# A change to a kernel

A Trainium2 kernel in raw Bass. Each change is traced through the code before it is run; then its result is given, and at the end why.

## The inputs

The reference program's inputs, by name, type and shape:

~~~text
x: float32 [4096, 128]
adj: float32 [4096, 4096]
L0_gnn_kernel: float32 [128, 128]
L0_gnn_bias: float32 [128]
L0_gnn_beta: float32 [4096]
L1_gnn_H_v: float32 [128, 1]
L2_gnn_W: float32 [128, 256]
L2_gnn_b: float32 [128]
L3_gnn_Wq: float32 [128, 128]
L3_gnn_bq: float32 [128]
L3_gnn_Wk: float32 [128, 128]
L3_gnn_bk: float32 [128]
L3_gnn_Wv: float32 [128, 128]
L3_gnn_bv: float32 [128]
L3_gnn_Ws: float32 [128, 128]
L3_gnn_bs: float32 [128]
L3_gnn_Wb: float32 [384, 1]
~~~

## The kernel

This version passes the check below. Parts that the changes do not touch are left out, as marked.

~~~python
from contextlib import ExitStack
import numpy as np
import concourse.bass as bass
from concourse import mybir
F32 = mybir.dt.float32
BF16 = mybir.dt.bfloat16
F16 = mybir.dt.float16
I32 = mybir.dt.int32
ALU = mybir.AluOpType
ACT = mybir.ActivationFunctionType
AX = mybir.AxisListType
P = 128
N = 4096
T = N // P
LEAD = 4
SPREAD = T - LEAD
NB = 8
BW = N // NB
TB = BW // P
# ... lines 20 to 23 left out
C = P // H
NC = N // P
# ... lines 26 to 32 stand in the diff
NBUF2 = 4
STEPS = -(-QUADS // TURN)
BEHIND = TURN + NBUF - 2
FLAT = QUADS + TURN + NBUF
ZERO_ROW = NB * P * T * TB
DB = 3
DT = DB * TB
FIXED = (T - DT) // NBUF2 - 1
PLAIN = T // NBUF - 1
EARLY = 4 * MQ
EACH = (DB * T - EARLY) // (FIXED * NBUF2)
# ... lines 44 to 50 stand in the diff
LOW = 0.1 * NEG
LAST_GROUPS = (0, 2 * TB, 4 * TB, T)
SCALE = float(np.float32(1.0) / np.float32(np.sqrt(C)))
def build(nc, x, adj_rows, k0, b0, beta, hv, w2, b2, wq, bq, wkvs, bkvs, wb, out, h1_table, h2_table, kv_table,
          adj_table, mask_table):
    ctx = ExitStack()
    with ctx:
        def sb(name, shape, dt=F32):
            return ctx.enter_context(nc.sbuf_tensor(name, shape, dt))
        def sem(name):
            return ctx.enter_context(nc.semaphore(name))
        x_sb = sb("x_sb", [P, T, P])
# ... lines 63 to 70 left out
        zeros = sb("zeros", [P, P])
# ... lines 72 to 94 left out
        iota_c = iota_s[:, 0:NC, :]
        iota_r = sb("iota_r", [P, T], F16)
# ... lines 97 to 102 stand in the diff
        pad_node = sb("pad_node", [P, 1])
        pad_row = sb("pad_row", [P, 1])
        from_node = sb("from_node", [P, 1])
        seen = sb("seen", [P, 2, TB, T])
# ... lines 107 to 115 stand in the diff
        chunk = sb("chunk", [P, TB, T], F16)
        present = sb("present", [P, 2, TB, NC])
        more = sb("more", [P, TB, NP])
# ... lines 119 to 122 left out
        bounds = sb("bounds", [P, T + 1], I32)
        step_at = sb("step_at", [P, STEPS])
        step_at2 = sb("step_at2", [P, MOST2])
        steps = sb("steps", [P, 2])
# ... lines 127 to 131 left out
        qval = sb("qval", [P, 3, 3])
# ... lines 133 to 141 stand in the diff
        selfterm = work[:, 16384:20480].rearrange("p (t f) -> p t f", t=T)
# ... lines 143 to 148 left out
        ag = work[:, 29568:30592].rearrange("p (h c n) -> p h c n", h=4, c=HALF)
# ... lines 150 to 152 left out
        ac = work[:, 0:NBUF * QW].rearrange("p (b c n) -> p b c n", b=NBUF, c=QC)
        hg1 = work[:, NBUF * QW:NBUF * QC * (2 * P + 1)].rearrange("p (b c f) -> p b c f", b=NBUF, c=QC)
        hg2 = work[:, 2048:4096].rearrange("p (b c f) -> p b c f", b=NBUF2, c=QC)
        kvg = work[:, 0:NBUF * 2 * QW].rearrange("p (b c f) -> p b c f", b=NBUF, c=QC)
# ... lines 157 to 178 left out
        xr = h_sb
# ... lines 180 to 185 left out
        iotas = sem("iotas")
# ... lines 187 to 189 left out
        flag_ready = sem("flag_ready")
# ... lines 191 to 202 left out
        link_s = sem("link_s")
# ... lines 204 to 212 stand in the diff
        qv_ready = sem("qv_ready")
        qv_done = sem("qv_done")
        tables_ready = sem("tables_ready")
        row_stored = [sem(f"row_stored{b}") for b in range(TB)]
        q_out = sem("q_out")
# ... lines 218 to 223 stand in the diff
        mean_done = sem("mean_done")
# ... lines 225 to 232 left out
        pv_done = {k: sem(f"pv_done{k}") for k in (1, 2, 3)}
# ... lines 234 to 238 left out
        mk_stored = [sem(f"mk_stored{b}") for b in range(2 * NBUF)]
# ... lines 240 to 256 left out
        block = ctx.enter_context(nc.Block())
# ... lines 258 to 282 left out
        link_ln = sem("link_ln")
# ... lines 284 to 291 stand in the diff
                return
            eng.wait_ge(s, value)
        def settle(eng):
            eng.nop(nofuse=True)
        def each_tile(eng, body, n=T):
# ... lines 297 to 301 left out
        def overlapped(eng, head, tail, lead=1, n=T):
# ... lines 303 to 315 left out
        def rows_of_before(k):
            return 4 * T * (k - 2) + 16 if k > 1 else 0
# ... lines 318 to 321 left out
        class Quad:
            def __init__(self, step, u, bufs=NBUF, per=None):
                self.per = per or (TURN if bufs == NBUF else bufs)
                self.bufs, self.u, self.b, self.q = bufs, u % self.per, u % bufs, self.per * step + u
                self.step = step + u // self.per if u // self.per else step
                self.turn = self.per // bufs * step + u // bufs
            def ahead(self, n):
                return Quad(self.step, self.u + n, self.bufs, self.per)
        def further_turns(eng):
            return eng.value_load(stepsi[0:1, 0:1], min_val=1, max_val=STEPS - PLAIN)
        def each_quad(eng, body, further=None):
# ... lines 333 to 340 left out
        def sparse_quads(eng, body, beside=None, between=None):
# ... lines 342 to 348 left out
            last = eng.value_load(stepsi[0:1, 1:2], min_val=FIXED + 1, max_val=MOST2)
# ... lines 350 to 358 left out
        def loads_of_layer_1(g, turns):
            return TURN // NBUF * turns + (1 if g.b < NBUF - 1 else 0)
        USES = PLAIN // 2 + 1
        def mask_buffer(g):
            return (g.q + NBUF) % (2 * NBUF) if isinstance(g.q, int) and g.q < NBUF * PLAIN else NBUF + g.u
        def unstaged(b):
# ... lines 365 to 387 stand in the diff
            def __call__(self, ins):
                self.n += 1
                assert self.n <= self.per
                ins.then_inc(self.s, 1)
                self.dve.wait_ge(self.s, self.base + self.n)
                settle(self.dve)
            def end(self):
                assert self.n == self.per, self.n
# ... lines 396 to 403 left out
        def _(sp):
            block_rows = adj_block
            sp.dma_start(x_sb[:, 0:LEAD, :], lead_rows(x)).then_inc(x_full[0], 16)
            sp.dma_start(x_sb[:, LEAD:T // 2, :], spread_rows(x)[:, 0:T // 2 - LEAD, :]).then_inc(x_full[0], 16)
            sp.dma_start(x_sb[:, T // 2:T, :], spread_rows(x)[:, T // 2 - LEAD:SPREAD, :]).then_inc(x_full[1], 16)
            with nc.allow_non_contiguous_dma(reason="small constants"):
                sp.dma_start(beta_sb[:, 0:LEAD], beta[0:LEAD * P].rearrange("(t p) -> p t", p=P)).then_inc(beta_full, 16)
                sp.dma_start(beta_sb[:, LEAD:T], beta[LEAD * P:N].rearrange("(p t) -> p t", t=SPREAD)).then_inc(beta_full, 16)
# ... lines 412 to 423 left out
            for j, (w, b) in enumerate(zip(wkvs, bkvs)):
                sp.dma_start(wkvs_sb[:, j * P:(j + 1) * P], w).then_inc(ld, 16)
# ... lines 426 to 438 stand in the diff
                    hi = min(width, lo + P)
                    with nc.allow_non_contiguous_dma(reason="a column of zeros"):
                        sp.dma_start(table[N:N + P, lo:hi], zeros[:, 0:hi - lo]).then_inc(pads, 16)
            def store_rows(k):
                table, row, ready = {2: (h2_table, None, post_done[2]),
                                     3: (kv_table, kvrow, post_done[3])}[k]
                with sp.Fori(0, T // TB) as i:
                    for b in range(TB):
                        sp.wait_ge(ready, TB * i + b + 1)
                        rows = table[0:N, :].rearrange("(p m) f -> p m f", p=P)[:, bass.ds(TB * i + b, 1), :]
                        got = h_sb[:, TB * i + b, :] if k == 2 else row[:, b, :]
                        sp.dma_start(rows.rearrange("p m f -> p (m f)"), got).then_inc(row_stored[b], 16)
            def adj_read(eng, k, q):
                if k == 3:
                    eng.wait_ge(s_read, H * q + 1)
                else:
                    s, n = {1: (lgT_ready, 1), 2: (pv_done[2], 2)}[k]
                    eng.wait_ge(s, q + n)
            def load_adj(k):
# ... lines 458 to 464 stand in the diff
                        t = quad_value(sp, quad_tile, q, T)
# ... lines 466 to 473 stand in the diff
                    b = mask_buffer(g)
                    sp.dma_start(mask_table[bass.ds(g.q * P, P), :], mk1[:, b, :]).then_inc(mk_stored[b], 16)
                def mask_stored(g):
                    if isinstance(g.q, int):
                        if g.q == 0:
                            return
                        sp.wait_ge(mk_stored[(g.q - 1 + NBUF) % (2 * NBUF)], 16 * ((g.q - 1) // (2 * NBUF) + 1))
                    else:
                        uses = g.turn - PLAIN + USES + (1 if g.u else 0)
                        sp.wait_ge(mk_stored[NBUF + (g.u - 1) % NBUF], 16 * uses)
                    settle(sp)
                    sp.sem_inc(mk_free, 1)
                def step(g):
                    adj_read(sp, k, g.q)
                    ahead = g.ahead(bufs - 1)
                    if k != 2 and not isinstance(ahead.q, int):
                        load_index(ahead)
# ... lines 491 to 499 stand in the diff
                    mask_stored(end)
                    sp.wait_ge(mk_ready, end.q + 3)
                    for n in range(NBUF - 1):
                        sp.dma_start(mask_table[bass.ds((end.q + n) * P, P), :], mk1[:, 0, :]).then_inc(mk_all, 16)
                    sp.wait_ge(mk_all, 16 * (NBUF - 1))
# ... lines 505 to 510 stand in the diff
                sp.wait_ge(list_read, 2 * n + 4)
                settle(sp)
                first = sp.value_load(pairs[0:1, bass.ds(n, 1)], min_val=0, max_val=QUADS // 2)
                end = sp.value_load(pairs[0:1, bass.ds(n + 1, 1)], min_val=1, max_val=QUADS // 2)
# ... lines 515 to 519 left out
            last = sp.value_load(pairs[0:1, 2 * NB:2 * NB + 1], min_val=1, max_val=QUADS // 2)
            sp.wait_ge(tables_ready, 1)
            sp.wait_ge(pads, 16 * 5)
            sp.wait_ge(adj_pads, 16 * BEHIND)
            for h in range(4):
                sp.wait_ge(ag_stored[h], 16 * last + 16)
                settle(sp)
            turns1 = load_adj(1)
            sp.wait_ge(link_e[1], 1)
# ... lines 529 to 538 left out
            for i in range(GROUPS):
                sp.wait_ge(fin_ready, i + 1)
                lo = FT * i if i else LEAD
                if i == 0:
                    sp.dma_start(lead_rows(out), x_sb[:, 0:LEAD, :]).then_inc(fin_out, 16)
                sp.dma_start(spread_rows(out)[:, lo - LEAD:FT * i + FT - LEAD, :],
                             x_sb[:, lo:FT * i + FT, :]).then_inc(fin_out, 16)
            sp.wait_ge(fin_out, 16 * (GROUPS + 1))
        @block.gpsimd
        def _(pool):
            for s in primed:
                pool.sem_inc(s, 1)
# ... lines 551 to 557 stand in the diff
            nc.gpsimd.iota(step_at[:, :], [[TURN, STEPS]], 0, 0, True).then_inc(iotas, 1)
            nc.gpsimd.iota(step_at2[:, :], [[NBUF2, MOST2]], 0, 0, True).then_inc(iotas, 1)
# ... lines 560 to 566 stand in the diff
            nc.gpsimd.memset(ident[:, :], 0.0).then_inc(cst, 1)
            nc.gpsimd.memset(ones[:, :], 1.0).then_inc(cst, 1)
            nc.gpsimd.memset(zeros[:, :], 0.0).then_inc(cst, 1)
            nc.gpsimd.memset(half_neg[:, :], 0.5 * NEG).then_inc(cst, 1)
# ... lines 571 to 596 stand in the diff
                        in_offset=bass.IndirectOffsetOnAxis(ap=adj_stage[:, h // 2, at:at + 1], axis=0)).then_inc(ag_full[h], 16)
# ... lines 598 to 602 left out
            with pool.Fori(0, 2 * NB) as n:
# ... lines 604 to 606 left out
                end = pool.value_load(pairs[0:1, bass.ds(n + 1, 1)], min_val=1, max_val=QUADS // 2)
                with pool.Fori(first, end) as i:
                    gather_pair(i)
            last = pool.value_load(pairs[0:1, 2 * NB:2 * NB + 1], min_val=1, max_val=QUADS // 2)
            for h in range(4):
# ... lines 612 to 634 stand in the diff
                def step(g):
                    pool.wait_ge(pv_done[k], g.q + 2)
                    gather(g.ahead(bufs - 1))
# ... lines 638 to 642 left out
                turns = further + PLAIN
                for b in range(TB):
                    pool.wait_ge(row_stored[b], rows_of_before(k + 1))
                for b in range(bufs - 1):
                    gather(Quad(0, b, bufs))
                steps = sparse_quads(pool, step) if k == 2 else each_quad(pool, step, further)
                for b in range(bufs - 1):
# ... lines 650 to 656 stand in the diff
            gather_nodes(2)
            pool.wait_ge(link_e[2], 5)
# ... lines 659 to 662 left out
        def _(act):
            def deviations(n, tiles=slice(0, T)):
                act.wait_ge(var_ready, n + 1)
                nc.scalar.activation(lnw[:, 3, tiles], lnw[:, 2, tiles], ACT.Sqrt).then_inc(std_ready, 1)
            def normalise(k):
# ... lines 668 to 670 left out
                def relu(t, b):
# ... lines 672 to 674 left out
                    nc.scalar.activation(to, x_sb[:, t, :], ACT.Relu, bias=nmean[:, bass.ds(t, 1)],
                                         scale=rstd[:, bass.ds(t, 1)]).then_inc(ht_ready[k], 1)
# ... lines 677 to 689 left out
                def store_group(b):
                    tiles = slice(FT * b, FT * b + FT)
# ... lines 692 to 731 left out
            def see(nb, b, first=False, final=False):
# ... lines 733 to 740 left out
                act.wait_ge(flag_ready, nb + 1)
# ... lines 742 to 760 left out
            act.wait_ge(list_read, T + 2)
# ... lines 762 to 769 stand in the diff
                act.wait_ge(mx_ready[1], q + 2)
# ... lines 771 to 773 left out
                nc.scalar.activation(e1[:, g.u % 2, :], ps[:, g.u % 2, :], ACT.Exp, bias=nbest[:, b:b + 1],
                                     accum_out=part[:, b:b + 1]).then_inc(e_ready[1], 1)
            def mask1(g):
                wait(act, mk_free, g.q + 1 - NBUF if isinstance(g.q, int) and g.q < NBUF * PLAIN else g.q + 1)
                nc.scalar.activation(mk1[:, mask_buffer(g), :], ps[:, g.u % 2, :], ACT.Relu, bias=half_neg[:, 0:1],
                                     scale=-1.0).then_inc(mk_ready, 1)
            def turned1(g):
                act.wait_ge(eT_done[1], g.q + 2)
                act.wait_ge(pv_done[1], g.q + 2)
# ... lines 783 to 866 left out
        def _(dve):
# ... lines 868 to 917 left out
            def seen_of(nb):
                return seen[:, bass.ds(nb % 2, 1), :, :].rearrange("p a t m -> p (a t) m")
            def present_of(nb):
# ... lines 921 to 927 stand in the diff
                before, of_tile = (ps[:, 5, 128 * n + 128:128 * n + 256] for n in range(2))
                flat = (lambda a: a[:, :, :].rearrange("p t m -> p (t m)"))
                link(nc.vector.tensor_tensor_scan(flat(run), flat(gate), of_tile, 0.0, ALU.mult, ALU.add))
# ... lines 931 to 953 left out
            def code(nb, j):
# ... lines 955 to 957 left out
                nc.vector.tensor_tensor(coded[:, b, 1, :, :], iota_c, chunk[:, j:j + 1, :]
                                        .to_broadcast([P, NC, T]), ALU.is_equal).then_inc(link_t, 1)
# ... lines 960 to 962 left out
                nc.vector.tensor_tensor(coded[:, b, 0, :, :], coded[:, b, 1, :, :], iota_r[:, :]
                                        .rearrange("p (a m) -> p a m", a=1).to_broadcast([P, NC, T]), ALU.mult).then_inc(coded_ready, 1)
# ... lines 965 to 967 left out
            def lists(nb, j):
# ... lines 969 to 975 stand in the diff
                got, there = ps[:, 7 if j % 2 else 3, P:P + NC], present_of(nb)[:, j, :]
                nc.vector.scalar_tensor_tensor(idxf[:, 0, :], got, from_node[:, 0:1], there, ALU.add, ALU.mult)
                link(nc.vector.scalar_tensor_tensor(idxf[:, 1, :], got, row0[:, bass.ds(n, 1)], there, ALU.add, ALU.mult))
# ... lines 979 to 982 left out
            def number_quads():
# ... lines 984 to 999 left out
# ... lines 1000 to 1009 stand in the diff
                    link(nc.vector.tensor_scalar(step_at[:, :], step_at[:, :], ends[:, T:T + 1], None, ALU.is_lt))
                    nc.vector.tensor_reduce(steps[:, 0:1], step_at[:, :], AX.X, ALU.add)
                    link(nc.vector.tensor_reduce(steps[:, 1:2], below[:, :], AX.X, ALU.add))
                    link(nc.vector.tensor_scalar(steps[:, 0:1], steps[:, 0:1], -1.0 * PLAIN, None, ALU.add))
                    link.end()
                    nc.vector.tensor_copy(stepsi[:, :], steps[:, :]).then_inc(tables_ready, 1)
                    dve.wait_ge(tables_ready, 1)
                return count, tiles, firsts
            def reduce_slot(nb, q):
                dve.wait_ge(slot_full[q], 16 * nb + 16 if not isinstance(nb, int) else 16 * (nb + 1))
# ... lines 1020 to 1085 left out
            for n in range(T // TB // 2):
                t = T // 2 + TB * n
# ... lines 1088 to 1096 stand in the diff
            nc.vector.tensor_scalar(pad_node[:, :], own[:, :], float(N), None, ALU.add)
# ... lines 1098 to 1108 stand in the diff
                block0(nb, nb - 1, nb - 2)
            list_quarters(NB - 2, 3)
# ... lines 1111 to 1120 stand in the diff
            list_quarters(NB - 1, 0)
            count, tiles, firsts = number_quads()
# ... lines 1123 to 1137 left out
            best, grown, nbest, alpha, part = (sm[:, 3 + NBUF * n:3 + NBUF * n + NBUF] for n in range(5))
# ... lines 1139 to 1144 stand in the diff
                link = Link(dve, link_a, 1, q)
                link(nc.vector.tensor_scalar(neg, ac[:, b, :, :].rearrange("p c n -> p (c n)"), 0.0, NEG,
# ... lines 1147 to 1152 left out
            def maxima(g):
# ... lines 1154 to 1162 left out
                nc.vector.tensor_scalar(nbest[:, b:b + 1], best[:, b:b + 1], -1.0, None, ALU.mult).then_inc(mx_ready[1], 1)
# ... lines 1164 to 1198 left out
            nc.vector.tensor_scalar(hmean, hsum, 1.0 / N, None, ALU.mult).then_inc(post_done[1], 1)
# ... lines 1200 to 1202 left out
            nc.vector.tensor_copy(acc, hmean.rearrange("p (a f) -> p a f", a=1)
                                  .to_broadcast([P, T + 1, P])).then_inc(state_reset[1], 1)
# ... lines 1205 to 1208 left out
            end = Quad(each_quad(dve, step1), 0)
            dve.wait_ge(e_ready[1], end.q + 3)
# ... lines 1211 to 1215 left out
            def step2(g):
                q, b = g.q, g.b
                t = quad_value(dve, quad_tile, q + begin2, T)
# ... lines 1219 to 1231 stand in the diff
            for n, rows in enumerate((wkvs_sb, bkvs_bc)):
                ins = nc.vector.tensor_tensor_reduce(out=junks[:, n, :], in0=rows[:, 2 * P:3 * P], in1=wb_bc[:, P:2 * P], scale=1.0,
# ... lines 1234 to 1238 left out
            begin2 = first_sparse(dve)
            def add_block(nb):
                rows = acc[:, TB * nb:TB * nb + TB, :]
# ... lines 1242 to 1303 left out
            def maxima3(g):
# ... lines 1305 to 1308 left out
                nc.vector.tensor_scalar(nbest3[:, b, :], best3[:, b, :], -SCALE, None, ALU.mult).then_inc(mx_ready[3], 1)
                nc.vector.tensor_scalar(capped3[:, (b + 1) % NBUF, :], best3[:, b, :], cap[:, bass.ds(q + 1, 1)], None,
                                        ALU.min).then_inc(cap_ready, 1)
            def turned3(g, c):
                dve.wait_ge(eT_done[3], QC * g.q + c + 2)
                dve.wait_ge(pv_done[3], g.q + 2)
                nc.vector.tensor_copy(eT[:, c, :, :], ps[:, 6, :].rearrange("p (h n) -> p h n", h=H)).then_inc(eT_outd, 1)
            def add_up3(g):
# ... lines 1317 to 1331 left out
                dve.wait_ge(pv_read[3], q + 3)
# ... lines 1333 to 1338 stand in the diff
                    return zed3[:, FT * i:FT * i + FT]
                def outputs(i):
                    tiles = slice(FT * i, FT * i + FT)
# ... lines 1342 to 1350 left out
                    nc.vector.tensor_tensor(sums, sums, xz[:, tiles, :], ALU.add).then_inc(z_ready, 1)
# ... lines 1352 to 1356 left out
                def blend(i):
                    tiles = slice(FT * i, FT * i + FT)
                    dve.wait_ge(scaled, i + 1)
                    nc.vector.tensor_tensor(x_sb[:, tiles, :], out_of(i), x_sb[:, tiles, :], ALU.add).then_inc(fin_ready, 1)
                def blend_tiles(i):
                    dve.wait_ge(gate_ready, i + 1)
                    for j in range(FT):
                        t = FT * i + j
                        ins = nc.vector.scalar_tensor_tensor(x_sb[:, t, :], fin[:, i, j, :], zed3[:, t:t + 1], x_sb[:, t, :],
# ... lines 1366 to 1372 stand in the diff
                    blend(i - 1)
                gate_of(GROUPS - 1)
# ... lines 1375 to 1386 left out
            nc.vector.tensor_scalar(capped3[:, 0, :], best3[:, NBUF - 1, :], cap[:, 0:1], None, ALU.min).then_inc(cap_ready, 1)
            nc.vector.memset(qT[:, T * P:(T + 1) * P], 0.0).then_inc(post_done[3], 1)
# ... lines 1389 to 1395 stand in the diff
                scores(Quad(0, b))
                maxima3(Quad(0, b))
            turned3(Quad(0, 0), 1)
            end = Quad(each_quad(dve, step3, further), 0)
            dve.wait_ge(e_ready[3], H * end.q + H + 3)
            settle(dve)
            finish3()
        @block.tensor
# ... lines 1404 to 1410 stand in the diff
                    return mm(ps[:, 6, :], ones[:, :], h1_rows[:, TB * b:TB * b + TB, 0:P], start=(b == 0), stop=(b == T // TB - 1))
                def turn(t, b):
# ... lines 1413 to 1415 left out
                def multiply(t, b):
                    pe.wait_ge(hT_ready, T * (k - 2) + t + 1)
                    wait(pe, post_done[k], t - 1)
                    rows, bank = hT[:, b % 2, :], 2 + b % 2
# ... lines 1420 to 1528 left out
            def step1(g):
# ... lines 1530 to 1534 left out
                    ins = nc.tensor.transpose(ps[:, 3, c * P:(c + 1) * P], e1[:, g.u % 2, c * P:(c + 1) * P], ident[:, :])
# ... lines 1536 to 1541 stand in the diff
                ins.then_inc(pv_done[1], 1)
            logits(Quad(0, 0))
# ... lines 1544 to 1546 left out
            def neighbours(g):
# ... lines 1548 to 1553 left out
                ins.then_inc(pv_done[2], 1)
# ... lines 1555 to 1578 left out
            last = sparse_quads(pe, neighbours, dense_part, lambda: turn_block(DB - 1))
            pe.wait_ge(pv_read[2], NBUF2 * last + 2)
            project(3)
# ... lines 1582 to 1587 stand in the diff
                    ins = nc.tensor.transpose(ps[:, 0, c * P:(c + 1) * P], kvg[:, b, c, 0:P], ident[:, :])
                ins.then_inc(kT_done, 1)
            def scores(g):
# ... lines 1591 to 1594 left out
                for h in range(H):
                    rows = slice(C * h, C * h + C)
                    mm(ps[:, 1 + h, :], qs[rows, b, :], kT[rows, :], start=True, stop=True).then_inc(s_done, 1)
# ... lines 1598 to 1627 left out
            turns3 = further + PLAIN
# ... lines 1629 to 1634 left out
def kernel(**inputs):
# ... lines 1636 to 1638 left out
    def by_tile(a):
        lead = a[:LEAD * P].reshape((LEAD, P) + a.shape[1:])
# ... lines 1641 to 1647 stand in the diff
        "hv": i["L1_gnn_H_v"], "w2": np.ascontiguousarray(i["L2_gnn_W"].T), "b2": i["L2_gnn_b"],
# ... lines 1649 to 1655 left out
    out = nc.dram_tensor("out_x", (N, P), F32, kind="ExternalOutput").ap()
# ... lines 1657 to 1663 stand in the diff
    r = run_bass_kernel_spmd(nc, [{"in_" + n: np.ascontiguousarray(v) for n, v in arrays.items()}], core_ids=[0])
    return r.results[0]["out_x"]
~~~

## The check

Each version is built for the chip and then run in the instruction-level simulator with its race detector on. The run must end, and the outputs must be finite and agree with the reference within bounds. A version can fail by a data race, a semaphore race, a deadlock, NaN or inf, wrong values, a read of memory that it has not written, or a refusal by the build. The simulator fills memory that was never written with NaN and refuses most reads of bytes that still belong to an earlier tile.

## Change 1, to the kernel above

~~~diff
--- before.py
+++ after.py
@@ -26,7 +26,10 @@
 QC = 4
 QW = QC * P
 HALF = QC // 2
-NP = N // QW
+GC = QC - 1
+GW = GC * P
+PARTS = (HALF, GC - HALF)
+NP = -(-N // GW)
 QUADS = T * NP
 NBUF = 4
 TURN = 4
@@ -44,7 +47,7 @@
 MOST2 = (T - DT) * NP // NBUF2
 FT = 8
 GROUPS = T // FT
-FIN_LINKS = 1 + 4 * GROUPS
+FIN_LINKS = 1 + 5 * GROUPS
 EPS = 1e-5
 NEG = -1e30
 HIGH = 1e30
@@ -97,6 +100,7 @@
         iota_n = sb("iota_n", [P, NC])
         sel = sb("sel", [P, NC])
         gate = sb("gate", [P, TB, T])
+        other = sb("other", [P, TB, 2 * T])
         iota_j = sb("iota_j", [P, TB, NP])
         row0 = sb("row0", [P, T])
         own = sb("own", [P, 1])
@@ -107,9 +111,9 @@
         flag = sb("flag", [P, TB, T], BF16)
         pos = sb("pos", [P, TB, T])
         run = sb("run", [P, TB, T])
-        stage = sb("stage", [P, NBUF, QC], I32)
-        adj_stage = sb("adj_stage", [P, 2, QC], I32)
-        node_flat = sb("node_flat", [P, FLAT * QC], I32)
+        stage = sb("stage", [P, NBUF, GC], I32)
+        adj_stage = sb("adj_stage", [P, 2, GC], I32)
+        node_flat = sb("node_flat", [P, FLAT * GC], I32)
         posi = sb("posi", [P, TB, T], I32)
         sloti = sb("sloti", [P, TB, T], I32)
         slot = sb("slot", [P, TB, T], F16)
@@ -133,9 +137,11 @@
         qdiag = sb("qdiag", [P, 3, P])
         quad_tile = sb("quad_tile", [P, 3 * P], I32)
         quad_first = sb("quad_first", [P, 3 * P])
+        quad_row = sb("quad_row", [P, 3 * P], I32)
+        quad_own = sb("quad_own", [P, 3 * P], I32)
         cap = sb("cap", [P, 3 * P])
         idxf = sb("idxf", [P, 2, NC])
-        adj_flat = sb("adj_flat", [P, FLAT * QC], I32)
+        adj_flat = sb("adj_flat", [P, FLAT * GC], I32)
         pairs = sb("pairs", [P, 2 * NB + 1], I32)
         last_pair = sb("last_pair", [P, 1], I32)
         ring = work[:, 0:4 * 4096].rearrange("p (q m n) -> p q m n", q=NQ, m=MQ)
@@ -204,9 +210,7 @@
         pads = sem("pads")
         adj_pads = sem("adj_pads")
         padded = sem("padded")
-        bounds_ready = sem("bounds_ready")
         adj_staged = sem("adj_staged")
-        first_staged = sem("first_staged")
         staged2 = sem("staged2")
         ag_full = [sem(f"ag_full{h}") for h in range(4)]
         ag_stored = [sem(f"ag_stored{h}") for h in range(4)]
@@ -218,6 +222,7 @@
         ac_full, hg_full = ({k: [sem(f"{name}{k}_{b}") for b in range(n)] for k, n in ((1, NBUF), (2, NBUF2))}
                             for name in ("ac_full", "hg_full"))
         ac_full[3], hg_full[3] = ac_full[1], hg_full[1]
+        own_full = [sem(f"own_full_{b}") for b in range(NBUF)]
         link_a = sem("link_a")
         link_e = {k: sem(f"link_e{k}") for k in (1, 2, 3)}
         state_reset = {k: sem(f"state_reset{k}") for k in (1, 2, 3)}
@@ -284,8 +289,6 @@
         link_up = sem("link_up")
         link_m = sem("link_m")
         link_u = sem("link_u")
-        link_w = sem("link_w")
-        xs_ready = sem("xs_ready")
         NLD = 14
         def wait(eng, s, value):
             if isinstance(value, int) and value <= 0:
@@ -365,23 +368,31 @@
             return PLAIN + (1 if b < NBUF - 1 else 0)
         def adj_loaded(eng, k, g, turns=None):
             if k == 2:
-                eng.wait_ge(ac_full[k][g.b], 16 * (g.turn + 1))
+                eng.wait_ge(ac_full[k][g.b], 48 * (g.turn + 1))
                 return
-            alone = {1: 1, 3: 2}[k]
+            alone = 2
             n = unstaged(g.b)
             if isinstance(g.turn, int) and g.turn < n:
                 loads = alone * (g.turn + 1)
             else:
                 loads = (alone + 1) * (g.turn + 1) - n
-            done = 2 * loads_of_layer_1(g, turns) - n if k == 3 else 0
+            done = 3 * loads_of_layer_1(g, turns) - n if k == 3 else 0
             eng.wait_ge(ac_full[k][g.b], 16 * loads + 16 * done)
         def nodes_gathered(eng, k, g, turns=None):
-            done = 16 * QC * loads_of_layer_1(g, turns) if k == 3 else 0
-            eng.wait_ge(hg_full[k][g.b], 16 * QC * (g.turn + 1) + done)
+            done = 16 * loads_of_layer_1(g, turns) if k == 3 else 0
+            eng.wait_ge(hg_full[k][g.b], 16 * GC * (g.turn + 1) + GC * done)
+        def own_loaded(eng, k, g, turns=None):
+            if k != 2:
+                done = 16 * loads_of_layer_1(g, turns) if k == 3 else 0
+                eng.wait_ge(own_full[g.b], 16 * (g.turn + 1) + done)
+        def tables_of(k):
+            return {1: (hg1, h1_table), 2: (hg2, h2_table), 3: (kvg, kv_table)}[k]
         def half_gathered(eng, i, h):
-            eng.wait_ge(ag_full[h], 32 * i + (64 if h % 2 else 32))
+            eng.wait_ge(ag_full[h], 16 * i + 32 if h % 2 else 32 * i + 32)
         def quad_value(eng, table, q, most):
             return eng.value_load(table[0:1, bass.ds(q, 1)], min_val=0, max_val=most)
+        def part(h):
+            return slice(0, PARTS[h % 2]), slice(h % 2 * HALF * P, (h % 2 * HALF + PARTS[h % 2]) * P)
         class Link:
             def __init__(self, dve, s, per, turn=0):
                 self.dve, self.s, self.per, self.base, self.n = dve, s, per, per * turn, 0
@@ -426,13 +437,15 @@
                 sp.dma_start(bkvs_bc[:, j * P:(j + 1) * P],
                              b.rearrange("(a f) -> a f", a=1).to_broadcast([P, P])).then_inc(ld, 16)
             def store_half(i, h):
-                sp.dma_start(adj_table[bass.ds((2 * i + h // 2) * P + P, P), h % 2 * HALF * P:(h % 2 + 1) * HALF * P]
-                             .rearrange("p (c n) -> p c n", c=HALF), ag[:, h, :, :]).then_inc(ag_stored[h], 16)
+                chunks, columns = part(h)
+                sp.dma_start(adj_table[bass.ds((2 * i + h // 2) * P + P, P), columns]
+                             .rearrange("p (c n) -> p c n", n=P), ag[:, h, chunks, :]).then_inc(ag_stored[h], 16)
             sp.wait_ge(padded, 3)
             for h in range(4):
                 spare = (QUADS + BEHIND + 3 + h // 2) * P
-                sp.dma_start(adj_table[spare:spare + P, h % 2 * HALF * P:(h % 2 + 1) * HALF * P]
-                             .rearrange("p (c n) -> p c n", c=HALF), ag[:, h, :, :]).then_inc(ag_stored[h], 16)
+                chunks, columns = part(h)
+                sp.dma_start(adj_table[spare:spare + P, columns]
+                             .rearrange("p (c n) -> p c n", n=P), ag[:, h, chunks, :]).then_inc(ag_stored[h], 16)
             sp.wait_ge(cst, 5)
             for table, width in ((h1_table, P + 1), (h2_table, P), (kv_table, 2 * P)):
                 for lo in range(0, width, P):
@@ -458,7 +471,7 @@
                 begin = first_sparse(sp) if k == 2 else 0
                 bufs = BUFS[k]
                 def load_index(g):
-                    sp.dma_start(stage[:, g.b, :], node_flat[:, bass.ds(QC * g.q, QC)]).then_inc(ac_full[k][g.b], 16)
+                    sp.dma_start(stage[:, g.b, :], node_flat[:, bass.ds(GC * g.q, GC)]).then_inc(ac_full[k][g.b], 16)
                 def load(g):
                     q, b = g.q + begin, g.b
                     if k == 3:
@@ -466,8 +479,16 @@
                         sp.dma_start(mk[:, b, :], mask_table[bass.ds(q * P, P), :]).then_inc(ac_full[k][b], 16)
                         sp.dma_start(qs[:, b, :], qT[:, bass.ds(t * P, P)]).then_inc(ac_full[k][b], 16)
                         return
-                    sp.dma_start(ac[:, b, :, :], adj_table[bass.ds(q * P + P, P), :]
-                                 .rearrange("p (c n) -> p c n", c=QC)).then_inc(ac_full[k][b], 16)
+                    sp.dma_start(ac[:, b, 0:GC, :], adj_table[bass.ds(q * P + P, P), :]
+                                 .rearrange("p (c n) -> p c n", c=GC)).then_inc(ac_full[k][b], 16)
+                    block = quad_value(sp, quad_own, q, T)
+                    sp.dma_start(ac[:, b, GC, :], adj_rows[bass.ds(block * P + ZERO_ROW, P), :]).then_inc(ac_full[k][b], 16)
+                def load_own(g):
+                    rows, table = tables_of(k)
+                    t = quad_value(sp, quad_row, g.q + begin, T - 1)
+                    own = table[0:N, :].rearrange("(p m) f -> p m f", p=P)[:, bass.ds(t, 1), :]
+                    sp.dma_start(rows[:, g.b, GC, :], own.rearrange("p m f -> p (m f)")).then_inc(
+                        ac_full[k][g.b] if k == 2 else own_full[g.b], 16)
                 def store_mask(g):
                     sp.wait_ge(mk_ready, g.q + 3)
                     settle(sp)
@@ -491,9 +512,17 @@
                     load(ahead)
                     if k == 1:
                         store_mask(g)
+                    sp.wait_ge(pv_done[k], g.q + 2)
+                    settle(sp)
+                    load_own(ahead)
+                    if k == 1:
                         mask_stored(g)
                 for b in range(bufs - 1):
                     load(Quad(0, b, bufs))
+                for b in range(TB):
+                    sp.wait_ge(row_stored[b], rows_of_before(k + 1))
+                for b in range(bufs - 1):
+                    load_own(Quad(0, b, bufs))
                 steps = sparse_quads(sp, step) if k == 2 else each_quad(sp, step)
                 if k == 1:
                     end = Quad(steps, 0)
@@ -505,6 +534,8 @@
                     settle(sp)
                 for b in range(bufs - 1):
                     adj_loaded(sp, k, Quad(steps, b, bufs), steps)
+                    settle(sp)
+                    own_loaded(sp, k, Quad(steps, b, bufs), steps)
                     settle(sp)
                 return steps
             with sp.Fori(0, 2 * NB) as n:
@@ -551,7 +582,7 @@
             nc.gpsimd.iota(iota_s[:, :, :], [[1, P], [0, T]], 0, 0, True).then_inc(iotas, 1)
             nc.gpsimd.iota(iota_r[:, :], [[1, T]], -N // 2, T, True).then_inc(iotas, 1)
             nc.gpsimd.iota(iota_n[:, :], [[P, NC]], 0, 1, True).then_inc(iotas, 1)
-            nc.gpsimd.iota(iota_j[:, :, :], [[0, TB], [QW, NP]], 0, 0, True).then_inc(iotas, 1)
+            nc.gpsimd.iota(iota_j[:, :, :], [[0, TB], [GW, NP]], 0, 0, True).then_inc(iotas, 1)
             nc.gpsimd.iota(row0[:, :], [[P * T * TB, NB], [1, TB]], -ZERO_ROW, -1, True).then_inc(iotas, 1)
             nc.gpsimd.iota(own[:, :], [[0, 1]], 0, 1, True).then_inc(iotas, 1)
             nc.gpsimd.iota(qnum[:, :], [[P, 3]], 0, 1, True).then_inc(iotas, 1)
@@ -560,7 +591,10 @@
             nc.gpsimd.memset(ones_b[:, :], 1.0).then_inc(iotas, 1)
             nc.gpsimd.memset(tri[:, :], 1.0).then_inc(iotas, 1)
             nc.gpsimd.memset(gate[:, :, :], 1.0).then_inc(iotas, 1)
-            pool.wait_ge(iotas, 12)
+            nc.gpsimd.memset(other[:, :, :], 1.0).then_inc(iotas, 1)
+            pool.wait_ge(iotas, 13)
+            nc.gpsimd.affine_select(out=other[:, :, :], in_=other[:, :, :], compare_op=ALU.not_equal, fill=0.0,
+                                    base=-T, pattern=[[-1, TB], [1, 2 * T]], channel_multiplier=0).then_inc(iotas, 1)
             nc.gpsimd.memset(gate[:, :, 0:1], 0.0).then_inc(iotas, 1)
             nc.gpsimd.affine_select(out=tri[:, :], in_=tri[:, :], compare_op=ALU.is_gt, fill=0.0,
                                     base=0, pattern=[[1, P]], channel_multiplier=-1).then_inc(iotas, 1)
@@ -571,26 +605,26 @@
             pool.wait_ge(cst, 4)
             nc.gpsimd.affine_select(out=ident[:, :], in_=ident[:, :], compare_op=ALU.not_equal, fill=1.0,
                                     base=0, pattern=[[-1, P]], channel_multiplier=1).then_inc(cst, 1)
-            nc.gpsimd.iota(node_flat[:, :], [[0, FLAT * QC]], N, 1, True).then_inc(padded, 1)
-            nc.gpsimd.iota(adj_flat[:, :], [[0, FLAT * QC]], ZERO_ROW, 1, True).then_inc(padded, 1)
+            nc.gpsimd.iota(node_flat[:, :], [[0, FLAT * GC]], N, 1, True).then_inc(padded, 1)
+            nc.gpsimd.iota(adj_flat[:, :], [[0, FLAT * GC]], ZERO_ROW, 1, True).then_inc(padded, 1)
             nc.gpsimd.memset(ag[:, :, :, :], 0.0).then_inc(padded, 1)
             pool.wait_ge(padded, 3)
             for h in (1, 3):
                 spare = (QUADS + BEHIND + 1 + h // 2) * P
-                for n in range(2):
-                    pool.dma_start(adj_table[spare:spare + P, n * HALF * P:(n + 1) * HALF * P]
-                                   .rearrange("p (c n) -> p c n", c=HALF), ag[:, h, :, :]).then_inc(ag_full[h], 16)
+                chunks, columns = part(h)
+                pool.dma_start(adj_table[spare:spare + P, columns]
+                               .rearrange("p (c n) -> p c n", n=P), ag[:, h, chunks, :]).then_inc(ag_full[h], 16)
             def place_quad(i, n):
                 pool.wait_ge(ag_stored[2 * n], 16 * i + 16)
                 half_gathered(pool, i - 1, 2 * n + 1)
                 settle(pool)
-                nc.gpsimd.tensor_copy(adj_stage[:, n, :], adj_flat[:, bass.ds(2 * QC * i + QC * n, QC)]).then_inc(adj_staged, 1)
+                nc.gpsimd.tensor_copy(adj_stage[:, n, :], adj_flat[:, bass.ds(2 * GC * i + GC * n, GC)]).then_inc(adj_staged, 1)
             def gather_half(i, h):
                 pool.wait_ge(adj_staged, 2 * i + h // 2 + 1)
                 if h % 2:
                     pool.wait_ge(ag_stored[h], 16 * i + 16)
                 settle(pool)
-                for c in range(HALF):
+                for c in range(PARTS[h % 2]):
                     at = h % 2 * HALF + c
                     nc.gpsimd.indirect_dma_start(
                         out=ag[:, h, c, :], out_offset=None, in_=adj_rows,
@@ -612,23 +646,21 @@
                 half_gathered(pool, last - 1, h)
                 settle(pool)
             def gather_nodes(k):
-                rows, table = {1: (hg1, h1_table), 2: (hg2, h2_table), 3: (kvg, kv_table)}[k]
+                rows, table = tables_of(k)
                 begin = first_sparse(pool) if k == 2 else 0
                 bufs = BUFS[k]
                 def place_index(g):
-                    nc.gpsimd.tensor_copy(stage[:, g.b, :], node_flat[:, bass.ds(QC * (g.q + begin), QC)]).then_inc(first_staged, 1)
+                    nc.gpsimd.tensor_copy(stage[:, g.b, :], node_flat[:, bass.ds(GC * (g.q + begin), GC)]).then_inc(staged2, 1)
                 def gather(g):
                     b = g.b
                     plain = k != 2 and isinstance(g.q, int)
-                    if k == 2 and isinstance(g.q, int) and g.q < NBUF2:
-                        pool.wait_ge(first_staged, b + 1)
-                    elif k == 2:
-                        pool.wait_ge(staged2, g.q - NBUF2 + 1)
+                    if k == 2:
+                        pool.wait_ge(staged2, g.q + 1)
                     elif not plain:
                         adj_loaded(pool, k, g, turns)
                     settle(pool)
-                    for c in range(QC):
-                        at = node_flat[:, QC * g.q + c:QC * g.q + c + 1] if plain else stage[:, b, c:c + 1]
+                    for c in range(GC):
+                        at = node_flat[:, GC * g.q + c:GC * g.q + c + 1] if plain else stage[:, b, c:c + 1]
                         nc.gpsimd.indirect_dma_start(
                             out=rows[:, b, c, :], out_offset=None, in_=table,
                             in_offset=bass.IndirectOffsetOnAxis(ap=at, axis=0)).then_inc(hg_full[k][b], 16)
@@ -650,7 +682,7 @@
                     nodes_gathered(pool, k, Quad(steps, b, bufs), turns)
                     settle(pool)
                 if k == 2:
-                    pool.wait_ge(staged2, bufs * steps)
+                    pool.wait_ge(staged2, bufs * steps + NBUF2)
                     settle(pool)
             pool.wait_ge(pads, 16 * 5)
             gather_nodes(1)
@@ -762,8 +794,8 @@
             settle(act)
             last = act.value_load(pairs[0:1, 2 * NB:2 * NB + 1], min_val=1, max_val=QUADS // 2)
             for n in range(BEHIND):
-                act.dma_start(adj_table[bass.ds(last * (2 * P) + (n + 1) * P, P), :].rearrange("p (c n) -> p c n", c=QC),
-                              zeros[:, :].rearrange("p (a n) -> p a n", a=1).to_broadcast([P, QC, P])).then_inc(adj_pads, 16)
+                act.dma_start(adj_table[bass.ds(last * (2 * P) + (n + 1) * P, P), :].rearrange("p (c n) -> p c n", c=GC),
+                              zeros[:, :].rearrange("p (a n) -> p a n", a=1).to_broadcast([P, GC, P])).then_inc(adj_pads, 16)
             grown, nbest, alpha, part = (sm[:, 3 + NBUF * n:3 + NBUF * n + NBUF] for n in range(1, 5))
             def exps1(g):
                 q, b = g.q, g.b
@@ -921,7 +953,8 @@
                 return present[:, bass.ds(nb % 2, 1), :, :].rearrange("p a t c -> p (a t) c")
             def mark(nb):
                 dve.wait_ge(slot_seen, SEEN * nb + SEEN + 1)
-                nc.vector.tensor_scalar(flag[:, :, :], seen_of(nb)[:, :, :], 0.0, None, ALU.not_equal).then_inc(flag_ready, 1)
+                nc.vector.scalar_tensor_tensor(flag[:, :, :], seen_of(nb)[:, :, :], 0.0, other[:, :, bass.ds(T - TB * nb, T)],
+                                               ALU.not_equal, ALU.mult).then_inc(flag_ready, 1)
             def place(nb):
                 link = Link(dve, link_i, 16, nb)
                 dve.wait_ge(place_done, nb + 1)
@@ -969,7 +1002,7 @@
                 n = nb * TB + j
                 link = Link(dve, link_l, 1, n)
                 begin = dve.value_load(bounds[0:1, bass.ds(n, 1)], min_val=0, max_val=QUADS - NP)
-                place = bass.ds(QC * begin, NC)
+                place = bass.ds(GC * begin, NC)
                 dve.wait_ge(list_read, n + 2)
                 dve.wait_ge(fold_done, n + 1)
                 settle(dve)
@@ -1000,10 +1033,12 @@
                 def tiles():
                     dve.wait_ge(qv_done, 1)
                     link(nc.vector.tensor_copy(quad_tile[:, :], ps[:, 1, 0:3 * P]))
+                    nc.vector.tensor_scalar(quad_row[:, :], quad_tile[:, :], T - 1, None, ALU.min)
                     diagonals(first)
                 def firsts():
                     dve.wait_ge(qv_done, 2)
                     link(nc.vector.tensor_copy(quad_first[:, :], ps[:, 1, 0:3 * P]))
+                    nc.vector.scalar_tensor_tensor(quad_own[:, :], quad_row[:, :], 1.0, quad_first[:, :], ALU.add, ALU.mult)
                     nc.vector.tensor_scalar(cap[:, :], quad_first[:, :], LOW - HIGH, HIGH, ALU.mult, ALU.add)
                     link(nc.vector.tensor_tensor(sparse[:, :], ends[:, T:T + 1], ends[:, DT:DT + 1], ALU.subtract))
                     nc.vector.tensor_scalar(below[:, :], step_at2[:, :], sparse[:, 0:1], None, ALU.is_lt)
@@ -1088,9 +1123,9 @@
                 dve.wait_ge(half_ready, TB * n + TB)
                 nc.vector.tensor_scalar(h_sb[:, t:t + TB, :], h_sb[:, t:t + TB, :], 0.0, None, ALU.max).then_inc(half_relu, 1)
             dve.wait_ge(cst, 5)
-            dve.wait_ge(iotas, 14)
+            dve.wait_ge(iotas, 16)
             dve.wait_ge(padded, 3)
-            link = Link(dve, link_s, 2)
+            link = Link(dve, link_s, 3)
             halves = qdiag[:, 0, 0:2 * NC]
             link(nc.vector.tensor_tensor(halves, ident[:, 0:2 * NC], ident[:, 2 * NC:4 * NC], ALU.add))
             nc.vector.tensor_tensor(sel[:, :], halves[:, 0:NC], halves[:, NC:2 * NC], ALU.add)
@@ -1098,11 +1133,10 @@
             nc.vector.tensor_scalar(pad_row[:, :], own[:, :], float(ZERO_ROW), None, ALU.add)
             nc.vector.tensor_scalar(from_node[:, :], own[:, :], -1.0, -0.5 * N, ALU.mult, ALU.add)
             link(nc.vector.tensor_scalar(row0[:, :], row0[:, :], 0.5 * N * TB, 1.0 / TB, ALU.add, ALU.mult))
-            link.end()
             nc.vector.memset(ends[:, 0:1], 0.0)
             nc.vector.memset(pairs[:, 0:1], 0.0)
-            nc.vector.memset(bounds[:, 0:1], 0.0).then_inc(bounds_ready, 1)
-            dve.wait_ge(bounds_ready, 1)
+            link(nc.vector.memset(bounds[:, 0:1], 0.0))
+            link.end()
             block0(0, None, None)
             block0(1, 0, None)
             with dve.Fori(2, NB) as nb:
@@ -1111,10 +1145,9 @@
             lists(NB - 2, 2)
             lists(NB - 2, 3)
             place(NB - 1)
-            link = Link(dve, link_s, 2, 1)
+            link = Link(dve, link_s, 3, 1)
             link(nc.vector.tensor_scalar(last_pair[:, :], ends[:, T:T + 1], 1.0, None, ALU.add))
             link(nc.vector.tensor_scalar(pairs[:, 2 * NB:2 * NB + 1], last_pair[:, :], 1, None, ALU.logical_shift_right))
-            link.end()
             code(NB - 1, 0)
             update(NB - 1)
             code(NB - 1, 1)
@@ -1139,6 +1172,7 @@
             def logits(g):
                 q, b = g.q, g.b
                 adj_loaded(dve, 1, g)
+                own_loaded(dve, 1, g)
                 nodes_gathered(dve, 1, g)
                 dve.wait_ge(lgT_ready, q + 1)
                 wait(dve, lg_done, q)
@@ -1219,13 +1253,13 @@
                 ahead = g.ahead(NBUF2)
                 nodes_gathered(dve, 2, g)
                 settle(dve)
-                nc.vector.tensor_copy(stage[:, b, :], node_flat[:, bass.ds(QC * (ahead.q + begin2), QC)]).then_inc(staged2, 1)
+                nc.vector.tensor_copy(stage[:, b, :], node_flat[:, bass.ds(GC * (ahead.q + begin2), GC)]).then_inc(staged2, 1)
                 dve.wait_ge(pv_done[2], q + 3)
                 settle(dve)
                 nc.vector.tensor_tensor(acc[:, t, :], acc[:, t, :], ps[:, b, 0:P], ALU.add).then_inc(pv_read[2], 1)
                 dve.wait_ge(pv_read[2], q + 3)
                 settle(dve)
-            link = Link(dve, link_w, 1)
+            link = Link(dve, link_s, 1, 5)
             nc.vector.tensor_tensor(wb_bc[:, 0:P], wb_bc[:, 0:P], wb_bc[:, 2 * P:3 * P], ALU.add)
             link(nc.vector.tensor_tensor(wb_bc[:, P:2 * P], wb_bc[:, P:2 * P], wb_bc[:, 2 * P:3 * P], ALU.subtract))
             link.end()
@@ -1333,6 +1367,7 @@
                 settle(dve)
             def finish3():
                 link = Link(dve, link_e[3], FIN_LINKS)
+                link.n = GROUPS
                 def out_of(i):
                     return fin[:, i, :, :]
                 def zeds(i):
@@ -1366,7 +1401,6 @@
                                                              ALU.mult, ALU.add)
                     ins.then_inc(fin_ready, 1)
                 link(nc.vector.reciprocal(rden3, acc3[:, 0:T, :, C:C + 1].rearrange("p t h a -> p t (h a)")))
-                dve.wait_ge(xs_ready, GROUPS)
                 outputs(0)
                 for i in range(1, GROUPS):
                     outputs(i)
@@ -1389,7 +1423,7 @@
             dve.wait_ge(post_done[3], T)
             for i in range(GROUPS):
                 tiles = slice(FT * i, FT * i + FT)
-                nc.vector.tensor_tensor(x_sb[:, tiles, :], x_sb[:, tiles, :], xr[:, tiles, :], ALU.add).then_inc(xs_ready, 1)
+                nc.vector.tensor_tensor(x_sb[:, tiles, :], x_sb[:, tiles, :], xr[:, tiles, :], ALU.add).then_inc(link_e[3], 1)
             further = further_turns(dve)
             turns3 = further + PLAIN
             for b in range(2):
@@ -1404,7 +1438,7 @@
         def _(pe):
             mm = nc.tensor.matmul
             pe.wait_ge(cst, 5)
-            pe.wait_ge(iotas, 14)
+            pe.wait_ge(iotas, 16)
             def project(k):
                 def add_rows(b):
                     pe.wait_ge(ht_ready[1], TB * b + TB)
@@ -1536,6 +1570,7 @@
                 ins.then_inc(eT_done[1], 1)
                 pe.wait_ge(eT_out[1], q + 2)
                 pe.wait_ge(pv_read[1], q + 1)
+                own_loaded(pe, 1, g)
                 nodes_gathered(pe, 1, g)
                 for c in range(QC):
                     ins = mm(ps[:, 4 + g.u % 2, 0:P], eT[:, c, 0, :], hg1[:, b, c, 0:P], start=(c == 0), stop=(c == QC - 1))
@@ -1582,6 +1617,7 @@
             pe.wait_ge(post_done[3], T)
             def turn_rows(g):
                 q, b = g.q, g.b
+                own_loaded(pe, 3, g, turns3)
                 nodes_gathered(pe, 3, g, turns3)
                 pe.wait_ge(kT_out, q + 1)
                 for c in range(QC):
@@ -1641,7 +1677,8 @@
         return np.concatenate([lead, a[LEAD * P:].reshape((P, SPREAD) + a.shape[1:]).swapaxes(0, 1)])
     tiles = by_tile(by_tile(i["adj"]).reshape(N, N).T).reshape(T, P, NB, TB, P)
     blocks = tiles.transpose(2, 1, 0, 3, 4).reshape(ZERO_ROW, P)
-    blocks = np.concatenate([blocks, np.zeros((P, P), blocks.dtype)])
+    own = [tiles[t, :, t // TB, t % TB, :] for t in range(T)]
+    blocks = np.concatenate([blocks, np.zeros((P, P), blocks.dtype)] + own)
     arrays = {
         "x": i["x"], "adj_rows": blocks,
         "k0": i["L0_gnn_kernel"], "b0": i["L0_gnn_bias"], "beta": i["L0_gnn_beta"],
@@ -1657,7 +1694,7 @@
     h1_table, h2_table, kv_table, adj_table = (
         nc.dram_tensor(n, shape, F32, kind="Internal").ap()
         for n, shape in (("h1_table", (N + P, P + 1)), ("h2_table", (N + P, P)), ("kv_table", (N + P, 2 * P)),
-                         ("adj_table", ((QUADS + BEHIND + 5) * P, QW))))
+                         ("adj_table", ((QUADS + BEHIND + 5) * P, GW))))
     mask_table = nc.dram_tensor("mask_table", ((QUADS + BEHIND + 1) * P, QW), BF16, kind="Internal").ap()
     build(nc, a["x"], a["adj_rows"], a["k0"], a["b0"], a["beta"], a["hv"], a["w2"], a["b2"],
           a["wq"], a["bq"], (a["wk"], a["wv"], a["ws"]), (a["bk"], a["bv"], a["bs"]), a["wb"], out, h1_table, h2_table, kv_table, adj_table, mask_table)
~~~

### Trace

1. The diff in order.
- Constants: GC=3, GW=384, PARTS=(2,1), NP=11, QUADS=352, FIN_LINKS=21.
- `other` added; `stage`, `adj_stage`, `node_flat` and `adj_flat` become GC wide; `quad_row` and `quad_own` are added.
- Semaphores: `bounds_ready`, `first_staged`, `link_w` and `xs_ready` go; four `own_full` come.
- Helpers: `adj_loaded` and `nodes_gathered` recounted; `own_loaded`, `tables_of` and `part` new.
- SP: half stores resized; `load` adds a block into `ac[:, b, GC, :]`; `load_own` writes `rows[:, g.b, GC, :]`, in prologue and step; tail waits grow.
- Pool: `other` memset and select, odd halves of one chunk, three gathers per quad, `staged2` takes over `first_staged`.
- ACT: zero fill of `adj_table` is GC wide.
- DVE: `mark` masks the own tile; `quad_row` and `quad_own` are computed; `link_s` and `link_e[3]` absorb waits.
- PE: `iotas` 16 and `own_loaded`. Host: own blocks appended; `adj_table` is GW wide.

2. Sizes. FLAT=352+4+4=360, so `node_flat` has 1080 columns. `place` ends at most at 3*341+32=1055, inside. Quad tables hold 384 entries and q stays at or below 358. Eleven quads of three chunks give 33 chunks, which covers NC=32. `adj_table` has QUADS+BEHIND+5 blocks and the last spare block is QUADS+BEHIND+4. All fit. The SBUF total cannot be formed from the printed lines; growth is about 4 KiB.

3. Own mask. `other` is zero where m = T+a. The slice starts at 32-4nb, so the zero lies at a+4nb, the tile's own column, for nb=0 (start 32), 4 (start 16) and 7 (start 4, end 36). Operands are three SBUF tensors and an immediate through `scalar_tensor_tensor`, legal on VectorE. `iotas` counts 13, then select, gate and tri make 16, which DVE and PE await before use.

4. Own block address. `quad_own` is (t+1) on a first quad and 0 elsewhere. Block 0 is the zero rows; block t+1 starts at ZERO_ROW+128+128t. The largest slice ends at 131072+32*128+128=135296, exactly the host array's length. `quad_row` is written before the `quad_first` link, and `quad_own` before the `tables_ready` increment that SP awaits, so the bytes exist before `quad_value`.

5. Halves. Odd h is primed with 16, then one gather per i. `16 * i + 32` at i=-1 asks 16, at i=0 asks 32: agrees. Even h: 32 per i, and `32 * i + 32` agrees. The odd column slice is 256:384, one chunk, matching `ag[:, h, 0:1, :]`.

6. Load counts. Layer 1 has two loads plain and three with an index: 2*(turn+1), then 3*(turn+1)-n. Layer 3 has mk and qs, also two. The layer 1 carry is 3L-n. Layer 2 has adj, block and own: 48 per turn. `own_full` has turns+1 loads for b<3 and turns for b=3, as `loads_of_layer_1` says. The counts close.

7. Merged link semaphores. `link_s`: values 1 to 3, then 4 and 5, then base 5 gives 6. `link_e[3]`: four increments from the x sums; `link.n = GROUPS`, so the first link awaits 5, which only all four sums plus the reciprocal reach. FIN_LINKS rises by 4 to match.

8. `staged2` now has increments from Pool and DVE. Four Pool copies give 4, and the tail asks `bufs * steps + NBUF2`, which totals correctly. Can gather(1)'s wait for 2 be met by copy 0 plus DVE's first increment? That increment follows quad 0's gather, issued after the copies if the omitted prologue places all four first. The Trainium skill gives GpSimdE a strict FIFO queue, but warns that the next Pool instruction is not held for completion by all cores. This remains possible but weaker, since the prologue lines are left out.

9. Deadlock around the new SP wait? Step q awaits `pv_done` q+2 before `mask_stored`. DVE reads quad q's result at q+3, so q+2 means quad q-1 finished. ACT would have to demand the mask of q+4 or a later one before turning q to close a cycle; `e1` and the logits banks are only two deep. No cycle is visible, though ACT's loop is left out.
The `row_stored` wait inside `load_adj(2)` needs `store_rows(2)` earlier on SP. Pool's gathers already needed it within that same load loop, so it precedes.

10. In-loop `load_own`. Buffer of q+3 is that of q-1; `sp.wait_ge(pv_done[k], g.q + 2)` and `settle(sp)` precede it. Readers of q-1 are done. Chunk 3 is written only by SP and chunks 0 to 2 only by Pool within one layer.

11. Across layers the views differ. `hg1` buffer b starts at 2048+516b with chunks of 129; `hg2` starts at 2048+512b with chunks of 128. SP's prologue in layer 2 writes `hg2[2][3]`, at offset 1024+384=1408 to 1536 from 2048. `hg1[2][2]` is 1032+258=1290 to 1419. They share 1408 to 1419. Buffer 1 shares 896 to 903 likewise.

12. Who writes `hg1[2][2]` last? Pool's look-ahead gather of quad end+2, which is padding. The only printed completion wait is Pool's own: `nodes_gathered(pool, k, Quad(steps, b, bufs), turns)`. PE's `step1` awaits the current g, and DVE's `logits` awaits its g; PE primes only `logits(Quad(0, 0))`. Nothing printed makes quad end+2 consumed.

13. Does Pool's wait reach SP before layer 2's `load_own`? SP's tail awaits `adj_loaded` and `own_loaded`, its own loads. Then come `link_e[1]`, raised by DVE, and `row_stored` at 144, raised by SP's own stores after `post_done[2]`. None is a Pool signal. SP's `ac` prologue loads touch only `work[:, 0:2048]`. The reverse direction, SP to Pool, is closed by `row_stored`; Pool to SP is not closed by any printed line. The skill's DMA page states that nothing orders DMAs across the 16 engines except a completion semaphore.

14. Layer 3 repeats it. `kvg[2][3]` is columns 2816 to 3072; `hg2[1][2]` is 2816 to 2944, written by Pool's look-ahead gather of quad end+1 in layer 2. SP awaits `row_stored` at 272, again its own stores. No printed line passes Pool's final `staged2` wait on to SP's layer 3 prologue. Lines 529 to 538 on SP are left out and could hold such a wait; no diff line adds one.

15. Weighing. Counts, addresses and shapes agree. The strongest finding is the cross-layer write: SP's new own-row DMA lands on bytes that Pool's trailing gather of the previous layer writes, with no printed wait between them. It needs no special data. The `staged2` merge is a second, less certain risk. A data race at the layer 1 to layer 2 change is the forecast; an unseen wait on SP or DVE would be what lets it pass.

Verdict before the run: it fails with a data race (chance of passing: 42 in 100).

### Result

The version failed with a semaphore race.

~~~text
SemaphoreRace: DVE (I-12222) increments semaphore 123:staged2 from 4 to 5 and is not ordered after Pool (I-5369)'s wait for it >= 2, which can be met by Pool (I-5316) (incremented it to 2) and also by this update: on hardware the wait may pass after either.
~~~

## Trying a fix

Step 8 found this: copy 1's increment to 2 is not ordered before DVE's increment from 4 to 5 of `staged2`, since `gather(0)` counts only copy 0. Early gathers must count all four copies. The ordering gap of steps 12 to 14 is closed too.

~~~diff
--- before.py
+++ after.py
@@ -538,4 +538,6 @@
                     own_loaded(sp, k, Quad(steps, b, bufs), steps)
                     settle(sp)
+                    nodes_gathered(sp, k, Quad(steps, b, bufs), steps)
+                    settle(sp)
                 return steps
             with sp.Fori(0, 2 * NB) as n:
@@ -656,5 +658,5 @@
                     plain = k != 2 and isinstance(g.q, int)
                     if k == 2:
-                        pool.wait_ge(staged2, g.q + 1)
+                        pool.wait_ge(staged2, NBUF2 if isinstance(g.q, int) and g.q < NBUF2 else g.q + 1)
                     elif not plain:
                         adj_loaded(pool, k, g, turns)
~~~

With `gather(0)` waiting for 4, DVE's first increment follows all four Pool increments, so no early wait can be met by it. Later waits count DVE's own ordered increments. The tail wait on SP orders trailing gathers before the next `load_own`. Risks are a deadlock if the omitted prologue places the fourth index later, register pressure on SP, and a hidden fault in other recounted waits. A pass is somewhat more likely than not. Chance of passing: 62 in 100.

The patched version passed the check.

The run confirms that the message goes away; it tests neither hunk alone and nothing on a chip. The `NBUF2` hunk cures the fault. "Early gathers must count all four copies" is too wide: only gather(0) needs the 4. "The ordering gap of steps 12 to 14 is closed too" rests on left-out SP lines; no run showed a gap. Whether the order that the SP wait adds was needed is not shown.

## Why change 1 failed

A later increment that could stand in for a pending one is safe for a wait only when it is ordered after that wait or after the increments that the wait counted; that is settled from the check's source. Before the change, Pool's copies had `first_staged` to themselves, so DVE could not stand in for a pending one. Harm on a chip is unclear: the copies' completion is not proved, but if the left-out prologue places all four first, one would have to outlast a whole gather issued after it.

The trace in hindsight. Step 8 asked the right question, about the very wait the message reports, then left it "possible but weaker" because of the unseen prologue. It leaned on issue order: even with all four copies placed first, gather(0)'s wait for 1 proves one completion. The printed `g.q + 1`, the single-engine `first_staged` wait it replaced, and `nodes_gathered` before DVE's `then_inc(staged2, 1)` were enough to rank it first. Matching totals in the tail wait say nothing about which increment meets an early wait.

Steps 11 to 15 put a cross-layer data race first. The overlap arithmetic holds (1408 to 1419, 896 to 903), but the missing order was inferred with SP lines 529 to 538 and others left out. No run reported that race. The patched version adds a wait on SP at that very place, so its pass does not tell whether an unseen wait already ordered those writes.

To carry over. When two semaphores with different incrementing engines are merged, check for each wait whether an increment of the second engine that it does not count is ordered neither after the wait nor after the increments that the wait counted, and so could stand in for a pending one; a wait for 1 does not prove that the later copies completed.
